# A change to a kernel

A Trainium2 kernel in raw Bass. Each change is traced through the code before it is run; then its result is given, and at the end why.

## The inputs

From the reference program:

~~~python
kernel_name = 'mk_decoder_preln_d2_seqx_r8_d2a8e2'
~~~

The reference program's inputs, by name, type and shape:

~~~text
x: float32 [16, 128, 128]
ctx_512: float32 [16, 120, 64]
L0_attn_W_in: float32 [128, 512]
L0_attn_W_delta: float32 [256, 256]
L0_attn_b_delta: float32 [256]
L0_attn_W_B: float32 [256, 16]
L0_attn_W_C: float32 [256, 16]
L0_attn_A_log: float32 [256, 16]
L0_attn_D_param: float32 [256]
L0_attn_W_out: float32 [256, 128]
L0_xattn_Wq: float32 [128, 128]
L0_xattn_bq: float32 [128]
L0_xattn_Wk: float32 [64, 128]
L0_xattn_bk: float32 [128]
L0_xattn_Wv: float32 [64, 128]
L0_xattn_bv: float32 [128]
L0_ffn_w_router: float32 [128, 8]
L0_ffn_w1: float32 [8, 128, 256]
L0_ffn_w3: float32 [8, 128, 256]
L0_ffn_w2: float32 [8, 256, 128]
L0_ffn_sw1: float32 [128, 256]
L0_ffn_sw3: float32 [128, 256]
L0_ffn_sw2: float32 [256, 128]
L1_attn_omega: float32 [1, 1, 256]
L1_attn_Win: float32 [512, 128]
L1_attn_Wl: float32 [256, 256]
L1_attn_bl: float32 [256]
L1_attn_Wv: float32 [256, 256]
L1_attn_bv: float32 [256]
L1_attn_Wout: float32 [128, 256]
L1_xattn_Wq: float32 [128, 128]
L1_xattn_bq: float32 [128]
L1_xattn_Wk: float32 [64, 128]
L1_xattn_bk: float32 [128]
L1_xattn_Wv: float32 [64, 128]
L1_xattn_bv: float32 [128]
L1_xattn_Wo: float32 [128, 128]
L1_xattn_bo: float32 [128]
L1_ffn_gate_wi: float32 [128, 512]
L1_ffn_gate_bi: float32 [512]
L1_ffn_gate_wo: float32 [512, 128]
L1_ffn_gate_bo: float32 [128]
L1_ffn_exp_wi: float32 [8, 128, 512]
L1_ffn_exp_bi: float32 [8, 512]
L1_ffn_exp_wo: float32 [8, 512, 128]
L1_ffn_exp_bo: float32 [8, 128]
~~~

## The kernel

This version passes the check below. Parts that the changes do not touch are left out, as marked.

~~~python
import numpy as np
import concourse.bass as bass
from concourse import mybir
from contextlib import ExitStack
F32 = mybir.dt.float32
BF16 = mybir.dt.bfloat16
ALU = mybir.AluOpType
ACT = mybir.ActivationFunctionType
AX = mybir.AxisListType
P = 128
B, T, D = 16, 128, 128
N = B * T
GB = 4
NG = B // GB
GT = GB * T
DI = 256
HI = DI // P
NS = 16
LK, DC = 120, 64
E = 8
H0 = 256
M0 = H0 // P
H1 = 512
M1 = H1 // P
NH, DK = 16, 8
HQ = 4
EPS = 1e-5
SELU_L = 1.0507009873554805
SELU_A = 1.6732632423543772
SELU_LA = SELU_L * SELU_A
NLN = 6
def decoder_program(nc, a, out):
    with ExitStack() as ctx:
        def sb(name, shape, dt=F32):
            return ctx.enter_context(nc.sbuf_tensor(name, shape, dt))
        def sem(name):
            return ctx.enter_context(nc.semaphore(name))
        ps = ctx.enter_context(nc.psum_tensor("ps", [P, 8, GT], F32))
        X = sb("X", [P, B, D])
        LN = sb("LN", [P, 2, N])
        xn = LN[:, 0, :].rearrange("p (b d) -> p b d", b=B)
        xnT = LN[:, 1, :]
        G = sb("G", [P, 6, HI, N])
        R = sb("R", [P, 4, 2, 2 * GT])
# ... lines 45 to 49 left out
        ones = sb("ones", [P, P])
# ... lines 51 to 55 left out
        diagD = sb("diagD", [P, HI, P])
        router = sb("router", [P, 6, B, E])
        cw0 = sb("cw0", [P, B, E + 1])
        cw1 = sb("cw1", [P, B, E])
        small = sb("small", [P, 4, B])
        coef = sb("coef", [P, 4, HI])
        bq1 = sb("bq1", [P, 1])
        ebs = sb("ebs", [P, E + 1, M1])
        mrec = sb("mrec", [P, HI, B])
        prec = sb("prec", [P, HI, B])
        rrec = sb("rrec", [P, HI, B])
        w = {}
        for name, shape in (
            ("W_in", [P, 4, P]), ("W_delta", [P, HI, DI]), ("b_delta", [P, HI]), ("W_BC", [P, HI, 2 * NS]),
            ("A_log", [P, HI, NS]), ("D_param", [P, HI]), ("W_out", [P, HI, D]),
# ... lines 71 to 82 left out
        S = {}
        for name in (
# ... lines 85 to 88 left out
            "diag_ready", "b_bcast", "c_bcast", "decay", "b_copied", "drive", "scanned", "hc", "y_acc", "y_gated", "a_out", "a_res",
            "q_mm", "q_ev", "k_mm", "k_ev", "v_mm", "v_ev", "sc_mm", "sc_max", "sc_exp", "pt_mm", "pt_ev", "pv_mm", "pv_res",
            "rt_mm", "rt_sub", "rt_exp", "rt_cw", "up_mm", "silu0", "hid0", "down0", "res0",
            "xz_mm", "xz_ev", "lv_mm", "lv_ev", "lam_done", "sq_done", "vv_mm", "w_done", "r_prod", "r_dot", "r_h",
            "g1_ready", "d_out", "d_res",
            "hq_mm", "hq_ev", "hk_mm", "hk_ev", "hv_mm", "hv_ev", "hs_mm", "hs_sub", "hs_exp", "ht_mm", "ht_ev", "ho_mm",
            "ho_norm", "hoT_mm", "hoT_ev", "hw_mm", "hw_res",
            "gu_mm", "g_act", "g_hid", "gl_mm", "gl_cw", "wt_mm", "wt_ev", "eb_mm", "eb_res",
# ... lines 97 to 100 left out
            def __init__(self, eng, s):
                self.eng, self.s, self.n = eng, s, 0
            def __call__(self, ins):
                self.n += 1
                ins.then_inc(self.s, 1)
                self.eng.wait_ge(self.s, self.n)
        block = ctx.enter_context(nc.Block())
        gcols = lambda g: slice(g * GT, (g + 1) * GT)
        gb = lambda g: slice(g * GB, (g + 1) * GB)
        GBUF = lambda i: G[:, i, :, :]
# ... lines 111 to 116 left out
        Bsb = R[:, 3, :, 0:GT]
# ... lines 118 to 125 left out
        gl = G[:, 3, 0, :].rearrange("p (b d) -> p b d", b=B)
        top = G[:, 3, 1, 0:B * 8].rearrange("p (b k) -> p b k", b=B)
        cwT = G[0:E, 5, 1, :].rearrange("p (b t) -> p b t", b=B)
        xi, z1, lam, vv, bb, ww = (GBUF(i) for i in range(6))
        sq = LN
        q1T = G[:, 0, 0, :]
        kb = G[:, 1:3, :, :].rearrange("p g h n -> p (g h n)")[:, 0:B * HQ * LK].rearrange(
# ... lines 133 to 142 left out
        def bank(i, n=1):
            return ps[:, i:i + n, :]
        @block.sync
        def _(sp):
            for g in range(NG):
                sp.dma_start(X[:, gb(g), :], a["x"].rearrange("b t d -> t b d")[:, gb(g), :]).then_inc(S["x_in"], 16)
            half = lambda ap: ap.rearrange("(k p) n -> p k n", p=P)
            row = lambda ap: ap.rearrange("(o n) -> o n", o=1)
            tiles = lambda ap: ap.rearrange("p (m n) -> p m n", n=P)
            def load(s, pairs):
                for name, src in pairs:
                    sp.dma_start(w[name][:], src).then_inc(S[s], 16)
            load("w_mamba", (("W_in", tiles(a["W_in"])), ("W_delta", half(a["W_delta"])), ("b_delta", a["b_delta"]),
                             ("W_BC", half(a["W_BC"])), ("A_log", half(a["A_log"])), ("D_param", a["D_param"]),
                             ("W_out", half(a["W_out"])), ("omega", a["omega"])))
            load("w_ctx", (("ctxT", a["ctxT"]), ("Wq0", a["Wq0"]), ("bq0", a["bq0"]), ("Wk0", a["Wk0"]),
                           ("Wv0", a["Wv0"]), ("router0", a["router0"])))
            load("w_lru", (("Win1", tiles(a["Win1"])), ("Wl", half(a["Wl"])), ("bl", a["bl"]),
                           ("Wv", half(a["Wv"])), ("bv", a["bv"]), ("Wout1", half(a["Wout1"]))))
            load("w_att", (("Wq1", a["Wq1"]), ("bq1", a["bq1"]), ("Wk1", a["Wk1"]), ("Wv1", a["Wv1"]),
                           ("Wo1", a["Wo1"]), ("bo1", row(a["bo1"]))))
            load("w_gate", (("gate_wi", tiles(a["gate_wi"])), ("gate_bi", a["gate_bi"]),
                            ("gate_wo", half(a["gate_wo"])), ("gate_bo", row(a["gate_bo"])),
                            ("exp_bi", a["exp_bi"]), ("exp_bo", a["exp_bo"])))
            def expert0(slot, s, w1, w3, w2):
                sp.dma_start(ew0[:, slot, 0, :], w1).then_inc(S[s], 16)
                sp.dma_start(ew0[:, slot, 1, :], w3).then_inc(S[s], 16)
                sp.dma_start(ew0[:, slot, 2, :].rearrange("p (m n) -> p m n", m=M0), half(w2)).then_inc(S[s], 16)
            expert0(0, "w_e0a", a["w1"][0], a["w3"][0], a["w2"][0])
            expert0(1, "w_e0b", a["w1"][1], a["w3"][1], a["w2"][1])
            for e in range(2, E + 1):
                sp.wait_ge(S["down0"], NG * (e - 1))
                if e < E:
                    expert0(e % 2, "w_e0b" if e % 2 else "w_e0a", a["w1"][e], a["w3"][e], a["w2"][e])
                else:
                    expert0(0, "w_e0a", a["sw1"], a["sw3"], a["sw2"])
            def expert1(slot, s, e):
                sp.dma_start(ew1[:, slot, 0, :], a["exp_wi"][e]).then_inc(S[s], 16)
                sp.dma_start(ew1[:, slot, 1, :].rearrange("p (m n) -> p m n", m=M1), half(a["exp_wo"][e])).then_inc(S[s], 16)
            sp.wait_ge(S["y_gated"], NG)
            for e in range(E):
                if e >= 2:
                    sp.wait_ge(S["down1"], NG * (e - 1))
                expert1(e % 2, "w_e1b" if e % 2 else "w_e1a", e)
            for g in range(NG):
                sp.wait_ge(S["res1"], NG * (E - 1) + g + 1)
                sp.dma_start(out.rearrange("b t d -> t b d")[:, gb(g), :], X[:, gb(g), :]).then_inc(S["out_sent"], 16)
            sp.wait_ge(S["out_sent"], 16 * NG)
        @block.gpsimd
        def _(pool):
            step = Chain(pool, S["pool_step"])
            gp = nc.gpsimd
            def rstd_of_ln(i):
                pool.wait_ge(S["ln_stats"], i + 1)
                gp.tensor_tensor(rstd[:], small[:, 0, :], mhalf[:], ALU.pow).then_inc(S["ln_rstd"], 1)
            gp.memset(mhalf[:], -0.5)
            step(gp.memset(ident[:], 0.0))
            step(gp.affine_select(out=ident[:], in_=ident[:], compare_op=ALU.not_equal, fill=1.0, base=0,
                                  pattern=[[-1, P]], channel_multiplier=1))
            gp.memset(ones[:], 1.0)
            step(gp.memset(sel[:], 0.0))
            for k in range(3):
                part = sel[32 * k:32 * k + 32, :, :]
                step(gp.affine_select(out=part, in_=part, compare_op=ALU.not_equal, fill=1.0, base=0,
                                      pattern=[[-1, 32], [0, P]], channel_multiplier=1))
            gp.memset(tri[:], 1.0)
            gp.memset(cw0[:], 1.0)
            step(gp.memset(hmask[:], 1.0))
            step(gp.affine_select(out=tri[:], in_=tri[:], compare_op=ALU.is_gt, fill=0.0, base=0,
                                  pattern=[[1, E], [-1, E]], channel_multiplier=0))
            for r in range(P // 32):
                part = hmask[32 * r:32 * r + 32, :]
                step(gp.affine_select(out=part, in_=part, compare_op=ALU.is_ge, fill=0.0, base=0,
                                      pattern=[[-DK, HQ]], channel_multiplier=1))
                step(gp.affine_select(out=part, in_=part, compare_op=ALU.is_ge, fill=0.0, base=DK - 1,
                                      pattern=[[DK, HQ]], channel_multiplier=-1))
            gp.memset(rstd[:], 0.0).then_inc(S["const"], 1)
            rstd_of_ln(0)
            for g in range(NG):
                pool.wait_ge(S["dl_done"], 2 * g + 2)
                for n in range(NS):
                    i, j = g * NS + n, n % 2
                    pool.wait_ge(S["b_copied"], i + 1)
                    if i >= 2:
                        pool.wait_ge(S["scanned"], i - 1)
                    gp.tensor_tensor(
                        dBu[:, j, :].rearrange("p (h n) -> p h n", h=HI), duT[:, :, gcols(g)],
                        Bsb[:, j:j + 1, :].broadcast_to([P, HI, GT]), ALU.mult).then_inc(S["drive"], 1)
            for i in range(1, NLN):
                rstd_of_ln(i)
        @block.scalar
        def _(act):
            sc = nc.scalar
            step = Chain(act, S["act_step"])
            def xnT_copy(i):
                for g in range(NG):
                    act.wait_ge(S["ln_tr"], i * NG + g + 1)
                    sc.copy(xnT[:, gcols(g)], bank(g)[:, 0, :]).then_inc(S["ln_xnT"], 1)
            act.wait_ge(S["w_mamba"], 16 * 8)
            step(sc.activation(negA[:].rearrange("p h n -> p (h n)"), w["A_log"][:].rearrange("p h n -> p (h n)"), ACT.Exp))
            step(sc.mul(negA[:].rearrange("p h n -> p (h n)"), negA[:].rearrange("p h n -> p (h n)"), -1.0))
            xnT_copy(0)
            for g in range(NG):
                for m in range(4):
                    act.wait_ge(S["in_mm"], 4 * g + m + 1)
                    dst = uT if m < HI else zT
                    sc.activation(dst[:, m % HI, gcols(g)], bank(4 + m)[:, 0, :], ACT.Silu).then_inc(S["in_silu"], 1)
            for g in range(NG):
                for m in range(HI):
                    act.wait_ge(S["dl_mm"], HI * g + m + 1)
                    sc.activation(tmpT[:, m, gcols(g)], bank(2 * (g % 2) + m)[:, 0, :], ACT.Abs,
                                  bias=w["b_delta"][:, m:m + 1]).then_inc(S["dl_abs"], 1)
            act.wait_ge(S["dl_abs"], HI * NG)
            step(sc.activation(tmpT[:], tmpT[:], ACT.Exp, scale=-1.0))
            sc.activation(tmpT[:], tmpT[:], ACT.Ln, bias=1.0).then_inc(S["dl_ln"], 1)
            for g in range(NG):
                act.wait_ge(S["dl_done"], 2 * g + 1)
                for n in range(NS):
                    i, j = g * NS + n, n % 2
                    if i >= 2:
                        act.wait_ge(S["scanned"], i - 1)
                    for m in range(HI):
                        sc.activation(
                            bank(2 * j + m)[:, 0, :].rearrange("p (b t) -> p b t", b=GB)[:, :, 1:T],
                            dT[:, m, gcols(g)].rearrange("p (b t) -> p b t", b=GB)[:, :, 1:T], ACT.Exp,
                            scale=negA[:, m, n:n + 1]).then_inc(S["decay"], 1)
                    act.wait_ge(S["b_bcast"], i + 1)
                    if i >= 2:
                        act.wait_ge(S["drive"], i - 1)
                    sc.copy(Bsb[:, j, :], bank(4)[:, 0, :]).then_inc(S["b_copied"], 1)
            xnT_copy(1)
            for g in range(NG):
                act.wait_ge(S["q_mm"], g + 1)
                sc.activation(qT[:, gcols(g)], bank(4 + g)[:, 0, :], ACT.Identity, bias=w["bq0"][:, 0:1]).then_inc(S["q_ev"], 1)
            for g in range(NG):
                act.wait_ge(S["v_mm"], g + 1)
                sc.copy(vS[0:LK, gb(g), :], bank(4 + g)[0:LK, 0, :].rearrange("p (b d) -> p b d", b=GB)).then_inc(S["v_ev"], 1)
            for g in range(NG):
                act.wait_ge(S["sc_max"], g + 1)
# ... lines 282 to 286 left out
            act.wait_ge(S["rt_sub"], 1)
            sc.activation(router[:, 1, :, :], router[:, 0, :, :], ACT.Exp).then_inc(S["rt_exp"], 1)
            for i in range((E + 1) * NG):
                for m in range(M0):
                    k = M0 * i + m
                    act.wait_ge(S["up_mm"], k + 1)
                    if i >= 2:
                        act.wait_ge(S["hid0"], k + 1 - 2 * M0)
                    sc.activation(sh[:, i % 2, m * GT:(m + 1) * GT], bank(m)[:, 0, :], ACT.Silu).then_inc(S["silu0"], 1)
            xnT_copy(3)
            for g in range(NG):
                for m in range(4):
                    act.wait_ge(S["xz_mm"], 4 * g + m + 1)
                    dst = xi if m < HI else z1
                    sc.activation(dst[:, m % HI, gcols(g)], bank(4 + m)[:, 0, :], ACT.Copy if m < HI else ACT.Silu)\
                        .then_inc(S["xz_ev"], 1)
            for g in range(NG):
                for m in range(4):
                    act.wait_ge(S["lv_mm"], 4 * g + m + 1)
                    if m < HI:
                        sc.activation(lam[:, m, gcols(g)], bank(m)[:, 0, :], ACT.Sigmoid,
                                      bias=w["bl"][:, m:m + 1]).then_inc(S["lv_ev"], 1)
                    else:
                        sc.activation(vv[:, m - HI, gcols(g)], bank(m)[:, 0, :], ACT.Identity,
                                      bias=w["bv"][:, m - HI:m - HI + 1]).then_inc(S["lv_ev"], 1)
            step(sc.activation(coef[:, 1, :], w["omega"][:], ACT.Abs))
            step(sc.activation(coef[:, 1, :], coef[:, 1, :], ACT.Exp, scale=-1.0))
            sc.activation(coef[:, 1, :], coef[:, 1, :], ACT.Ln, bias=1.0).then_inc(S["omega_ln"], 1)
            act.wait_ge(S["coef_done"], 1)
            act.wait_ge(S["lv_ev"], 4 * NG)
            for m in range(HI):
                sc.activation(lam[:, m, :], lam[:, m, :], ACT.Exp, scale=coef[:, 2, m:m + 1]).then_inc(S["lam_done"], 1)
            xnT_copy(4)
            for g in range(NG):
                act.wait_ge(S["hq_mm"], g + 1)
                sc.activation(q1T[:, gcols(g)], bank(4 + g)[:, 0, :], ACT.Identity, bias=w["bq1"][:, 0:1]).then_inc(S["hq_ev"], 1)
            for g in range(NG):
                act.wait_ge(S["hv_mm"], g + 1)
                sc.copy(va[0:LK, gb(g), :, 0:DK],
                        bank(4 + g)[0:LK, 0, :].rearrange("p (b h d) -> p b h d", b=GB, h=NH)).then_inc(S["hv_ev"], 1)
            def head_out_copy(b):
                act.wait_ge(S["hoT_mm"], b + 1)
                if b >= 1:
                    act.wait_ge(S["hw_mm"], b)
                sc.copy(o1T, bank(7)[:, 0, 0:P]).then_inc(S["hoT_ev"], 1)
            for b in range(B):
                for q in range(2):
# ... lines 334 to 336 left out
                    sc.activation(e1[:, 8 * q:8 * q + 8, :], p1[:, 8 * q:8 * q + 8, :], ACT.Exp,
                                  scale=float(DK) ** -0.5).then_inc(S["hs_exp"], 1)
                for q in range(2):
                    act.wait_ge(S["ht_mm"], 2 * b + q + 1)
# ... lines 341 to 347 left out
            xnT_copy(5)
            def selu(i, slot, banks, lin_bias, exp_bias, mm_s, act_s):
                for m in range(M1):
                    act.wait_ge(S[mm_s], M1 * i + m + 1)
                    sc.activation(G[:, 0, slot, m * GT:(m + 1) * GT], banks[:, m, :], ACT.Exp, bias=exp_bias[m])
                    sc.activation(G[:, 1, slot, m * GT:(m + 1) * GT], banks[:, m, :], ACT.Relu, bias=lin_bias[m],
                                  scale=SELU_L).then_inc(S[act_s], 1)
            act.wait_ge(S["coef_sp"], 1)
            for g in range(NG):
# ... lines 357 to 368 left out
        def _(dve):
            v = nc.vector
            step = Chain(dve, S["dve_step"])
            def layer_norm(i):
                for b in range(B):
                    v.bn_stats(stats[:, b, :], X[:, b, :]) if b < B - 1 else step(v.bn_stats(stats[:, b, :], X[:, b, :]))
                for b in range(B):
                    v.bn_aggr(mv[:, b, :], stats[:, b, :]) if b < B - 1 else step(v.bn_aggr(mv[:, b, :], stats[:, b, :]))
                v.tensor_scalar(small[:, 0, :], mv[:, :, 1], EPS, None, ALU.add).then_inc(S["ln_stats"], 1)
                dve.wait_ge(S["ln_rstd"], i + 1)
                for b in range(B):
                    ins = v.tensor_scalar(xn[:, b, :], X[:, b, :], mv[:, b, 0:1], rstd[:, b:b + 1], ALU.subtract, ALU.mult)
                    if b % GB == GB - 1:
                        ins.then_inc(S["ln_xn"], 1)
# ... lines 383 to 459 left out
            for g in range(NG):
                dve.wait_ge(S["pv_mm"], g + 1)
                for b in range(GB):
                    bi = g * GB + b
                    v.scalar_tensor_tensor(X[:, bi, :], bank(g)[:, 0, b * D:(b + 1) * D], small[:, 3, bi:bi + 1], X[:, bi, :],
                                           ALU.mult, ALU.add).then_inc(S["pv_res"], 1)
            dve.wait_ge(S["pv_res"], B)
            layer_norm(2)
            dve.wait_ge(S["rt_mm"], 1)
            lg = bank(7)[:, 0, 0:B * E].rearrange("p (b e) -> p b e", b=B)
            step(v.tensor_reduce(small[:, 1, :], lg, AX.X, ALU.max))
            v.tensor_tensor(router[:, 0], lg, small[:, 1, :].unsqueeze(2).broadcast_to([P, B, E]), ALU.subtract).then_inc(S["rt_sub"], 1)
            dve.wait_ge(S["rt_exp"], 1)
            choose(router[:, 1], cw0[:, :, 0:E]).then_inc(S["rt_cw"], 1)
            dve.wait_ge(S["rt_cw"], 1)
            def add_expert(i, cw, e, dn, rs):
                g = i % NG
                dve.wait_ge(S[dn], i + 1)
                for b in range(GB):
                    bi = g * GB + b
                    ins = v.scalar_tensor_tensor(X[:, bi, :], bank(4 + i % 2)[:, 0, b * D:(b + 1) * D], cw[:, bi, e:e + 1],
                                                 X[:, bi, :], ALU.mult, ALU.add)
                ins.then_inc(S[rs], 1)
# ... lines 483 to 497 left out
            dve.wait_ge(S["omega_ln"], 1)
            step(v.tensor_tensor(coef[:, 3, :], coef[:, 0, :], coef[:, 1, :], ALU.add))
            v.tensor_scalar(coef[:, 2, :], coef[:, 3, :], -8.0, None, ALU.mult).then_inc(S["coef_done"], 1)
            dve.wait_ge(S["lv_ev"], 4 * NG)
            for m in range(HI):
                v.tensor_tensor(sq[:, m, :], vv[:, m, :], vv[:, m, :], ALU.mult).then_inc(S["sq_done"], 1)
            for m in range(HI):
                dve.wait_ge(S["lam_done"], m + 1)
                step(v.tensor_scalar(bb[:, m, :], lam[:, m, :], -1.0, 1.0, ALU.mult, ALU.add))
                step(v.tensor_tensor(bb[:, m, :], bb[:, m, :], xi[:, m, :], ALU.mult))
            for g in range(NG):
                dve.wait_ge(S["vv_mm"], g + 1)
                dve.wait_ge(S["vv_mm"], NG)
                step(v.reciprocal(LN[:, 0, gcols(g)], bank(g)[:, 0, :]))
                step(v.scalar_tensor_tensor(ww[:, :, gcols(g)], vv[:, :, gcols(g)], -2.0,
                                            LN[:, 0:1, gcols(g)].broadcast_to([P, HI, GT]), ALU.mult, ALU.mult))
                step(v.tensor_tensor(ww[:, :, gcols(g)], ww[:, :, gcols(g)], lam[:, :, gcols(g)], ALU.mult))
            at = lambda buf, t: buf.rearrange("p h (b t) -> p h b t", b=B)[:, :, :, bass.ds(t, 1)].rearrange("p h b o -> p h (b o)")
            pdot = bank(4)[:, :, 0:B].broadcast_to([P, HI, B])
            n0 = step.n
            with dve.Fori(1, T) as t:
                k = t * 5
                v.tensor_tensor(mrec[:], at(vv, t), at(xi, t - 1), ALU.mult).then_inc(S["r_prod"], 1)
                v.tensor_tensor(prec[:], at(lam, t), at(xi, t - 1), ALU.mult).then_inc(S["r_h"], 1)
                dve.wait_ge(S["r_h"], t * 4 - 3)
                v.tensor_tensor(prec[:], prec[:], at(bb, t), ALU.add).then_inc(S["r_h"], 1)
                dve.wait_ge(S["r_dot"], t)
                v.tensor_tensor(rrec[:], at(ww, t), pdot, ALU.mult).then_inc(S["r_h"], 1)
                dve.wait_ge(S["r_h"], t * 4 - 1)
                v.tensor_tensor(at(xi, t), rrec[:], prec[:], ALU.add).then_inc(S["r_h"], 1)
                dve.wait_ge(S["r_h"], t * 4)
            for g in range(NG):
                v.tensor_tensor(bb[:, :, gcols(g)], xi[:, :, gcols(g)], z1[:, :, gcols(g)], ALU.mult).then_inc(S["g1_ready"], 1)
            for g in range(NG):
                dve.wait_ge(S["d_out"], g + 1)
                v.tensor_tensor(X[:, gb(g), :], X[:, gb(g), :], bank(g)[:, 0, :].rearrange("p (b d) -> p b d", b=GB),
                                ALU.add).then_inc(S["d_res"], 1)
            dve.wait_ge(S["d_res"], NG)
            layer_norm(4)
            for g in range(NG):
# ... lines 538 to 541 left out
            for j in range(HQ):
                v.tensor_scalar(kb[:, :, j, :], k1T[:], hmask[:, j:j + 1], None, ALU.mult).then_inc(S["hk_ev"], 1)
            for b in range(B + 2):
                if b < B:
# ... lines 546 to 557 left out
                if 1 <= b <= B:
# ... lines 559 to 563 left out
                    v.tensor_tensor(o1.rearrange("p (h d) -> p h d", h=NH), po[:, :, 0:DK],
                                    o1r.unsqueeze(2).broadcast_to([P, NH, DK]), ALU.mult).then_inc(S["ho_norm"], 1)
                if b >= 2:
                    c = b - 2
                    dve.wait_ge(S["hw_mm"], c + 1)
                    v.tensor_tensor(X[:, c, :], X[:, c, :], bank(7)[:, 0, P:2 * P], ALU.add).then_inc(S["hw_res"], 1)
            dve.wait_ge(S["hw_res"], B)
            layer_norm(5)
# ... lines 572 to 574 left out
            def selu_sum(i, slot, a_s, h_s):
                dve.wait_ge(S[a_s], M1 * (i + 1))
                step(v.tensor_scalar(G[:, 0, slot, :], G[:, 0, slot, :], 1.0, 1.0, ALU.min, ALU.subtract))
                v.scalar_tensor_tensor(G[:, 2, slot, :], G[:, 0, slot, :], SELU_LA, G[:, 1, slot, :], ALU.mult,
                                       ALU.add).then_inc(S[h_s], 1)
# ... lines 580 to 620 left out
        def _(pe):
            mm = nc.tensor.matmul
            def transpose_xn(i):
                for g in range(NG):
                    pe.wait_ge(S["ln_xn"], i * NG + g + 1)
                    for b in range(GB):
                        ins = nc.tensor.transpose(bank(g)[:, 0, b * T:(b + 1) * T], xn[:, g * GB + b, :], ident[:])
                    ins.then_inc(S["ln_tr"], 1)
            def down(i, ks, lhs, rhs, o, width=D):
                for b in range(GB):
                    for k in range(ks):
                        ins = mm(bank(o)[:, 0, b * width:(b + 1) * width], lhs(k, b), rhs(k), start=k == 0, stop=k == ks - 1)
                return ins
# ... lines 634 to 659 left out
            def broadcast(bank_i, r, g, s):
                mm(bank(bank_i)[:, 0, :], sel[:, r, :], bc3[:, gcols(g)],
                   start=True, stop=True).then_inc(S[s], 1)
            def b_ahead(n, g, i):
                pe.wait_ge(S["b_copied"], i + 2)
                broadcast(4, n, g, "b_bcast")
            def c_row(n, g, i):
                pe.wait_ge(S["hc"], i)
                broadcast(5, n + NS, g, "c_bcast")
            def y_sum(i, j, last=False):
                pe.wait_ge(S["hc"], i + 1)
                for m in range(HI):
                    ins = mm(bank(6 + m)[:, 0, :], ident[:], hC[:, j, m * GT:(m + 1) * GT], start=False, stop=last,
                             skip_group_check=True)
                ins.then_inc(S["y_acc"], 1)
# ... lines 675 to 733 left out
            for i in range((E + 1) * NG + 1):
                e, g = divmod(i, NG)
                if i < (E + 1) * NG:
                    if g == 0:
                        pe.wait_ge(S["w_e0b" if e % 2 else "w_e0a"], 48 * (e // 2 + 1))
                    for m in range(M0):
                        if i:
# ... lines 741 to 746 left out
                if i >= 1:
# ... lines 748 to 752 left out
                    down(c, M0, lambda k, b: hidr[:, c % 2, k * GT + b * T:k * GT + (b + 1) * T],
                         lambda k: ew0[:, sl, 2, k * D:(k + 1) * D], 4 + c % 2).then_inc(S["down0"], 1)
            transpose_xn(3)
            pe.wait_ge(S["w_lru"], 16 * 6)
            for g in range(NG):
                pe.wait_ge(S["ln_xnT"], 3 * NG + g + 1)
                for m in range(4):
                    if g:
                        pe.wait_ge(S["xz_ev"], 4 * g - 3 + m)
                    mm(bank(4 + m)[:, 0, :], w["Win1"][:, m, :], xnT[:, gcols(g)], start=True, stop=True).then_inc(S["xz_mm"], 1)
            for g in range(NG):
                pe.wait_ge(S["xz_ev"], 4 * g + 4)
                for m in range(4):
                    if g:
                        pe.wait_ge(S["lv_ev"], 4 * g - 3 + m)
                    wt = w["Wl"] if m < HI else w["Wv"]
                    for k in range(HI):
                        ins = mm(bank(m)[:, 0, :], wt[:, k, (m % HI) * P:(m % HI + 1) * P], xi[:, k, gcols(g)],
                                 start=k == 0, stop=k == HI - 1)
                    ins.then_inc(S["lv_mm"], 1)
            pe.wait_ge(S["sq_done"], HI)
            for g in range(NG):
                for k in range(HI):
                    ins = mm(bank(g)[:, 0, :], ones[:], sq[:, k, gcols(g)], start=k == 0, stop=k == HI - 1)
                ins.then_inc(S["vv_mm"], 1)
            with pe.Fori(1, T) as t:
                pe.wait_ge(S["r_prod"], t)
                mm(bank(4)[:, 0, 0:B], ones[:], mrec[:, 0, :], start=True, stop=False)
                mm(bank(4)[:, 0, 0:B], ones[:], mrec[:, 1, :], start=False, stop=True).then_inc(S["r_dot"], 1)
            for g in range(NG):
                pe.wait_ge(S["g1_ready"], g + 1)
                down(g, HI, lambda k, b: bb[:, k, (g * GB + b) * T:(g * GB + b + 1) * T], lambda k: w["Wout1"][:, k, :], g)\
                    .then_inc(S["d_out"], 1)
            transpose_xn(4)
            pe.wait_ge(S["w_att"], 16 * 6)
            for g in range(NG):
                pe.wait_ge(S["ln_xnT"], 4 * NG + g + 1)
                mm(bank(4 + g)[:, 0, :], w["Wq1"][:], xnT[:, gcols(g)], start=True, stop=True).then_inc(S["hq_mm"], 1)
            for g in range(NG):
                mm(bank(g)[:, 0, 0:GB * LK], w["Wk1"][:], w["ctxT"][:, gb(g), :].rearrange("p b k -> p (b k)"),
                   start=True, stop=True).then_inc(S["hk_mm"], 1)
            for g in range(NG):
                pe.wait_ge(S["hq_ev"], g + 1)
# ... lines 796 to 798 left out
            def head_scores(b, q):
                for r in range(2 * q, 2 * q + 2):
                    rows = slice(32 * r, 32 * r + 32)
                    ins = mm(bank(r)[:, 0, 0:HQ * LK], q1T[rows, b * T:(b + 1) * T],
                             kb[rows, b, :, :].rearrange("p j k -> p (j k)"), start=True, stop=True)
                ins.then_inc(S["hs_mm"], 1)
            def head_out_transpose(b):
                pe.wait_ge(S["ho_norm"], b + 1)
                if b:
                    pe.wait_ge(S["hw_res"], b)
                nc.tensor.transpose(bank(7)[:, 0, 0:P], o1, ident[:]).then_inc(S["hoT_mm"], 1)
            def head_out(b):
                pe.wait_ge(S["hoT_ev"], b + 1)
                mm(bank(7)[:, 0, P:2 * P], o1T, w["Wo1"][:], start=True, stop=False)
                mm(bank(7)[:, 0, P:2 * P], ones[0:1, :], w["bo1"][:], start=False, stop=True).then_inc(S["hw_mm"], 1)
            pe.wait_ge(S["hk_ev"], NG + 1 + HQ)
            head_scores(0, 0)
# ... lines 816 to 841 left out
            def logits(g):
                pe.wait_ge(S["g_hid"], g + 1)
                for b in range(GB):
                    o = bank(4 + g)[:, 0, b * D:(b + 1) * D]
                    for m in range(M1):
                        mm(o, G[:, 2, g % 2, m * GT + b * T:m * GT + (b + 1) * T], w["gate_wo"][:, m, :], start=m == 0, stop=False)
                    ins = mm(o, ones[0:1, :], w["gate_bo"][:], start=False, stop=True)
                ins.then_inc(S["gl_mm"], 1)
# ... lines 850 to 891 left out
def kernel(**inputs):
# ... lines 893 to 896 left out
    I = {k: _np.asarray(v) for k, v in inputs.items()}
# ... lines 898 to 913 left out
    for name, src in (("Win1", "Win"), ("Wl", "Wl"), ("Wv", "Wv"), ("Wout1", "Wout")):
# ... lines 915 to 922 left out
    for name, v in lay.items():
        v = _np.ascontiguousarray(v)
        arrays[f"in_{name}_dram"] = v
        args[name] = nc.dram_tensor(f"in_{name}_dram", v.shape, _mybir.dt.from_np(v.dtype), kind="ExternalInput").ap()
    res = nc.dram_tensor("out_0_dram", (B, T, D), F32, kind="ExternalOutput").ap()
# ... lines 928 to 931 left out
~~~

## The check

Each version is built for the chip and then run in the instruction-level simulator with its race detector on. The run must end, and the outputs must be finite and agree with the reference within bounds. A version can fail by a data race, a semaphore race, a deadlock, NaN or inf, wrong values, a read of memory that it has not written, or a refusal by the build. The simulator fills memory that was never written with NaN and refuses most reads of bytes that still belong to an earlier tile. The race detector takes semaphore waits and drains, with what follows from them, as order. Queue order serves between TensorE's matmuls and transposes, except in the row-tile case below; on another engine it does not order a compute instruction's write after an earlier compute instruction's read, whatever the distance. It also counts as data races, when nothing orders them, two engines on one PSUM bank and 32-partition quadrant, reads included; two matmuls from different row tiles of one tiling mode into one bank and quadrant; and two Pool instructions in which different Q7 cores both read or both write the same 16 partitions, the cores being counted from each operand's start partition. A wait on an engine's compute instruction covers its earlier compute instructions. Most reads of SBUF or PSUM bytes last written under another tensor's name are refused, padding included.

## Change 1, to the kernel above

~~~diff
--- before.py
+++ after.py
@@ -29,6 +29,7 @@
 SELU_A = 1.6732632423543772
 SELU_LA = SELU_L * SELU_A
 NLN = 6
+UR = 8
 def decoder_program(nc, a, out):
     with ExitStack() as ctx:
         def sb(name, shape, dt=F32):
@@ -59,11 +60,13 @@
         cw1 = sb("cw1", [P, B, E])
         small = sb("small", [P, 4, B])
         coef = sb("coef", [P, 4, HI])
-        bq1 = sb("bq1", [P, 1])
         ebs = sb("ebs", [P, E + 1, M1])
-        mrec = sb("mrec", [P, HI, B])
-        prec = sb("prec", [P, HI, B])
+        nones = diagD[:, 0, :]
+        lm = sb("lm", [P, 2, 2, HI, B])
+        grec = sb("grec", [P, 2, HI, B])
         rrec = sb("rrec", [P, HI, B])
+        sdot = sb("sdot", [P, B])
+        acc = sb("acc", [P, B])
         w = {}
         for name, shape in (
             ("W_in", [P, 4, P]), ("W_delta", [P, HI, DI]), ("b_delta", [P, HI]), ("W_BC", [P, HI, 2 * NS]),
@@ -89,8 +92,8 @@
             "diag_ready", "b_bcast", "c_bcast", "decay", "b_copied", "drive", "scanned", "hc", "y_acc", "y_gated", "a_out", "a_res",
             "q_mm", "q_ev", "k_mm", "k_ev", "v_mm", "v_ev", "sc_mm", "sc_max", "sc_exp", "pt_mm", "pt_ev", "pv_mm", "pv_res",
             "rt_mm", "rt_sub", "rt_exp", "rt_cw", "up_mm", "silu0", "hid0", "down0", "res0",
-            "xz_mm", "xz_ev", "lv_mm", "lv_ev", "lam_done", "sq_done", "vv_mm", "w_done", "r_prod", "r_dot", "r_h",
-            "g1_ready", "d_out", "d_res",
+            "xz_mm", "xz_ev", "l_mm", "l_ev", "v2_mm", "v2_ev", "lam_done", "z_silu", "sq_done", "vv_mm", "vv_read", "nb_done",
+            "w_done", "dots_in", "vl_done", "r_dot", "r_s", "r_r", "r_acc", "r_g", "r_h", "r_lm", "g1_ready", "d_out", "d_res",
             "hq_mm", "hq_ev", "hk_mm", "hk_ev", "hv_mm", "hv_ev", "hs_mm", "hs_sub", "hs_exp", "ht_mm", "ht_ev", "ho_mm",
             "ho_norm", "hoT_mm", "hoT_ev", "hw_mm", "hw_res",
             "gu_mm", "g_act", "g_hid", "gl_mm", "gl_cw", "wt_mm", "wt_ev", "eb_mm", "eb_res",
@@ -126,7 +129,11 @@
         gl = G[:, 3, 0, :].rearrange("p (b d) -> p b d", b=B)
         top = G[:, 3, 1, 0:B * 8].rearrange("p (b k) -> p b k", b=B)
         cwT = G[0:E, 5, 1, :].rearrange("p (b t) -> p b t", b=B)
-        xi, z1, lam, vv, bb, ww = (GBUF(i) for i in range(6))
+        xi, z1, lam, vv, nb, ww = (GBUF(i) for i in range(6))
+        vb = LN[:]
+        vw = R[:, 1:3, :, :].rearrange("p h s n -> p h (s n)")
+        rvv = R[:, 3, :, :].rearrange("p s n -> p (s n)")
+        col = lambda t, k: (t - k % 4) * (B // 4)
         sq = LN
         q1T = G[:, 0, 0, :]
         kb = G[:, 1:3, :, :].rearrange("p g h n -> p (g h n)")[:, 0:B * HQ * LK].rearrange(
@@ -228,7 +235,28 @@
                     gp.tensor_tensor(
                         dBu[:, j, :].rearrange("p (h n) -> p h n", h=HI), duT[:, :, gcols(g)],
                         Bsb[:, j:j + 1, :].broadcast_to([P, HI, GT]), ALU.mult).then_inc(S["drive"], 1)
-            for i in range(1, NLN):
+            step(gp.memset(nones[:], -1.0))
+            for i in range(1, 4):
+                rstd_of_ln(i)
+            tok = lambda buf, g: buf[:, :, gcols(g)].rearrange("p h (b t) -> p h b t", b=GB)
+            for g in range(NG):
+                for buf, src, ready in ((vb, nb, "vv_read"), (vw, ww, "w_done")):
+                    pool.wait_ge(S[ready], g + 1)
+                    if buf is vb:
+                        pool.wait_ge(S["nb_done"], g + 1)
+                    gp.memset(tok(buf, g)[:, :, :, 0:1], 0.0)
+                    gp.tensor_tensor(tok(buf, g)[:, :, :, 1:T], tok(vv, g)[:, :, :, 1:T], tok(src, g)[:, :, :, 0:T - 1],
+                                     ALU.mult).then_inc(S["dots_in"], 1)
+            at = lambda buf, t: buf.rearrange("p h (b t) -> p h b t", b=B)[:, :, :, bass.ds(t, 1)].rearrange("p h b o -> p h (b o)")
+            def add_drive(t, k):
+                pool.wait_ge(S["r_lm"], t)
+                gp.tensor_tensor(grec[:, k % 2], lm[:, (k - 1) % 2, 0], at(nb, t), ALU.subtract).then_inc(S["r_g"], 1)
+            with pool.Fori(0, T - 2 * UR + 1, UR) as t0:
+                for k in range(1, UR + 1):
+                    add_drive(t0 + k, k)
+            for t in range(T - UR + 1, T):
+                add_drive(t, t % UR)
+            for i in range(4, NLN):
                 rstd_of_ln(i)
         @block.scalar
         def _(act):
@@ -255,10 +283,18 @@
             act.wait_ge(S["dl_abs"], HI * NG)
             step(sc.activation(tmpT[:], tmpT[:], ACT.Exp, scale=-1.0))
             sc.activation(tmpT[:], tmpT[:], ACT.Ln, bias=1.0).then_inc(S["dl_ln"], 1)
+            def b_copy(i):
+                act.wait_ge(S["b_bcast"], i + 1)
+                if i >= 2:
+                    act.wait_ge(S["drive"], i - 1)
+                sc.copy(Bsb[:, i % 2, :], bank(4)[:, 0, :]).then_inc(S["b_copied"], 1)
+            b_copy(0)
             for g in range(NG):
                 act.wait_ge(S["dl_done"], 2 * g + 1)
                 for n in range(NS):
                     i, j = g * NS + n, n % 2
+                    if i + 1 < NG * NS:
+                        b_copy(i + 1)
                     if i >= 2:
                         act.wait_ge(S["scanned"], i - 1)
                     for m in range(HI):
@@ -266,10 +302,6 @@
                             bank(2 * j + m)[:, 0, :].rearrange("p (b t) -> p b t", b=GB)[:, :, 1:T],
                             dT[:, m, gcols(g)].rearrange("p (b t) -> p b t", b=GB)[:, :, 1:T], ACT.Exp,
                             scale=negA[:, m, n:n + 1]).then_inc(S["decay"], 1)
-                    act.wait_ge(S["b_bcast"], i + 1)
-                    if i >= 2:
-                        act.wait_ge(S["drive"], i - 1)
-                    sc.copy(Bsb[:, j, :], bank(4)[:, 0, :]).then_inc(S["b_copied"], 1)
             xnT_copy(1)
             for g in range(NG):
                 act.wait_ge(S["q_mm"], g + 1)
@@ -293,29 +325,29 @@
                     if i >= 2:
                         act.wait_ge(S["hid0"], k + 1 - 2 * M0)
                     sc.activation(sh[:, i % 2, m * GT:(m + 1) * GT], bank(m)[:, 0, :], ACT.Silu).then_inc(S["silu0"], 1)
-            xnT_copy(3)
-            for g in range(NG):
-                for m in range(4):
-                    act.wait_ge(S["xz_mm"], 4 * g + m + 1)
-                    dst = xi if m < HI else z1
-                    sc.activation(dst[:, m % HI, gcols(g)], bank(4 + m)[:, 0, :], ACT.Copy if m < HI else ACT.Silu)\
-                        .then_inc(S["xz_ev"], 1)
-            for g in range(NG):
-                for m in range(4):
-                    act.wait_ge(S["lv_mm"], 4 * g + m + 1)
-                    if m < HI:
-                        sc.activation(lam[:, m, gcols(g)], bank(m)[:, 0, :], ACT.Sigmoid,
-                                      bias=w["bl"][:, m:m + 1]).then_inc(S["lv_ev"], 1)
-                    else:
-                        sc.activation(vv[:, m - HI, gcols(g)], bank(m)[:, 0, :], ACT.Identity,
-                                      bias=w["bv"][:, m - HI:m - HI + 1]).then_inc(S["lv_ev"], 1)
             step(sc.activation(coef[:, 1, :], w["omega"][:], ACT.Abs))
             step(sc.activation(coef[:, 1, :], coef[:, 1, :], ACT.Exp, scale=-1.0))
             sc.activation(coef[:, 1, :], coef[:, 1, :], ACT.Ln, bias=1.0).then_inc(S["omega_ln"], 1)
+            xnT_copy(3)
             act.wait_ge(S["coef_done"], 1)
-            act.wait_ge(S["lv_ev"], 4 * NG)
+            def xz_copy(g):
+                for m in range(4):
+                    act.wait_ge(S["xz_mm"], 4 * g + m + 1)
+                    sc.copy((xi if m < HI else z1)[:, m % HI, gcols(g)], bank(4 + m)[:, 0, :]).then_inc(S["xz_ev"], 1)
+            xz_copy(0)
+            for g in range(NG):
+                if g + 1 < NG:
+                    xz_copy(g + 1)
+                for m in range(HI):
+                    act.wait_ge(S["l_mm"], HI * g + m + 1)
+                    sc.activation(lam[:, m, gcols(g)], bank(m)[:, 0, :], ACT.Sigmoid, bias=w["bl"][:, m:m + 1])\
+                        .then_inc(S["l_ev"], 1)
+                for m in range(HI):
+                    act.wait_ge(S["l_ev"], HI * g + m + 1)
+                    sc.activation(lam[:, m, gcols(g)], lam[:, m, gcols(g)], ACT.Exp, scale=coef[:, 2, m:m + 1])\
+                        .then_inc(S["lam_done"], 1)
             for m in range(HI):
-                sc.activation(lam[:, m, :], lam[:, m, :], ACT.Exp, scale=coef[:, 2, m:m + 1]).then_inc(S["lam_done"], 1)
+                sc.activation(z1[:, m, :], z1[:, m, :], ACT.Silu).then_inc(S["z_silu"], 1)
             xnT_copy(4)
             for g in range(NG):
                 act.wait_ge(S["hq_mm"], g + 1)
@@ -498,36 +530,68 @@
             dve.wait_ge(S["omega_ln"], 1)
             step(v.tensor_tensor(coef[:, 3, :], coef[:, 0, :], coef[:, 1, :], ALU.add))
             v.tensor_scalar(coef[:, 2, :], coef[:, 3, :], -8.0, None, ALU.mult).then_inc(S["coef_done"], 1)
-            dve.wait_ge(S["lv_ev"], 4 * NG)
-            for m in range(HI):
-                v.tensor_tensor(sq[:, m, :], vv[:, m, :], vv[:, m, :], ALU.mult).then_inc(S["sq_done"], 1)
-            for m in range(HI):
-                dve.wait_ge(S["lam_done"], m + 1)
-                step(v.tensor_scalar(bb[:, m, :], lam[:, m, :], -1.0, 1.0, ALU.mult, ALU.add))
-                step(v.tensor_tensor(bb[:, m, :], bb[:, m, :], xi[:, m, :], ALU.mult))
-            for g in range(NG):
+            tok = lambda buf, g: buf[:, :, gcols(g)].rearrange("p h (b t) -> p h b t", b=GB)
+            def v_and_square(g):
+                for m in range(HI):
+                    dve.wait_ge(S["v2_mm"], HI * g + m + 1)
+                    v.tensor_scalar(vv[:, m, gcols(g)], bank(2 - 2 * m)[:, 0, :], w["bv"][:, m:m + 1], None, ALU.add)\
+                        .then_inc(S["v2_ev"], 1)
+                dve.wait_ge(S["v2_ev"], HI * (g + 1))
+                v.tensor_tensor(sq[:, :, gcols(g)], vv[:, :, gcols(g)], vv[:, :, gcols(g)], ALU.mult).then_inc(S["sq_done"], 1)
+            v_and_square(0)
+            for g in range(NG):
+                dve.wait_ge(S["lam_done"], HI * (g + 1))
+                step(v.memset(tok(lam, g)[:, :, :, 0:1], 0.0))
+                v.scalar_tensor_tensor(nb[:, :, gcols(g)], lam[:, :, gcols(g)], 1.0, xi[:, :, gcols(g)], ALU.subtract,
+                                       ALU.mult).then_inc(S["nb_done"], 1)
+                if g + 1 < NG:
+                    v_and_square(g + 1)
                 dve.wait_ge(S["vv_mm"], g + 1)
-                dve.wait_ge(S["vv_mm"], NG)
-                step(v.reciprocal(LN[:, 0, gcols(g)], bank(g)[:, 0, :]))
+                ins = v.reciprocal(rvv[:, gcols(g)], bank(3)[:, 0, :])
+                ins.then_inc(S["vv_read"], 1)
+                dve.wait_ge(S["vv_read"], g + 1)
                 step(v.scalar_tensor_tensor(ww[:, :, gcols(g)], vv[:, :, gcols(g)], -2.0,
-                                            LN[:, 0:1, gcols(g)].broadcast_to([P, HI, GT]), ALU.mult, ALU.mult))
-                step(v.tensor_tensor(ww[:, :, gcols(g)], ww[:, :, gcols(g)], lam[:, :, gcols(g)], ALU.mult))
+                                            rvv[:, gcols(g)].unsqueeze(1).broadcast_to([P, HI, GT]), ALU.mult, ALU.mult))
+                v.tensor_tensor(ww[:, :, gcols(g)], ww[:, :, gcols(g)], lam[:, :, gcols(g)], ALU.mult).then_inc(S["w_done"], 1)
+            for g in range(NG):
+                dve.wait_ge(S["dots_in"], 2 * (g + 1))
+                v.tensor_tensor(tok(vv, g)[:, :, :, 0:T - 1], tok(vv, g)[:, :, :, 1:T], tok(lam, g)[:, :, :, 0:T - 1],
+                                ALU.mult).then_inc(S["vl_done"], 1)
             at = lambda buf, t: buf.rearrange("p h (b t) -> p h b t", b=B)[:, :, :, bass.ds(t, 1)].rearrange("p h b o -> p h (b o)")
-            pdot = bank(4)[:, :, 0:B].broadcast_to([P, HI, B])
-            n0 = step.n
-            with dve.Fori(1, T) as t:
-                k = t * 5
-                v.tensor_tensor(mrec[:], at(vv, t), at(xi, t - 1), ALU.mult).then_inc(S["r_prod"], 1)
-                v.tensor_tensor(prec[:], at(lam, t), at(xi, t - 1), ALU.mult).then_inc(S["r_h"], 1)
-                dve.wait_ge(S["r_h"], t * 4 - 3)
-                v.tensor_tensor(prec[:], prec[:], at(bb, t), ALU.add).then_inc(S["r_h"], 1)
+            lamvl = G[:, 2:4, :, :]
+            def to_next(t, k):
+                src = lamvl.rearrange("p i h (b t) -> p i h b t", b=B)[:, :, :, :, bass.ds(t + 1, 1)]
+                h = at(xi, t).unsqueeze(1).broadcast_to([P, 2, HI, B])
+                return v.tensor_tensor(lm[:, k % 2], src.rearrange("p i h b o -> p i h (b o)"), h, ALU.mult)
+            def advance(t, k, last=False):
+                slot = lambda first: ps[:, first + k % 4, bass.ds(col(t, k), B)]
                 dve.wait_ge(S["r_dot"], t)
-                v.tensor_tensor(rrec[:], at(ww, t), pdot, ALU.mult).then_inc(S["r_h"], 1)
-                dve.wait_ge(S["r_h"], t * 4 - 1)
-                v.tensor_tensor(at(xi, t), rrec[:], prec[:], ALU.add).then_inc(S["r_h"], 1)
-                dve.wait_ge(S["r_h"], t * 4)
-            for g in range(NG):
-                v.tensor_tensor(bb[:, :, gcols(g)], xi[:, :, gcols(g)], z1[:, :, gcols(g)], ALU.mult).then_inc(S["g1_ready"], 1)
+                v.tensor_tensor(sdot[:], slot(0), acc[:], ALU.add).then_inc(S["r_s"], 1)
+                dve.wait_ge(S["r_s"], t)
+                v.tensor_tensor(rrec[:], at(ww, t), sdot[:].unsqueeze(1).broadcast_to([P, HI, B]), ALU.mult)\
+                    .then_inc(S["r_r"], 1)
+                if not last:
+                    nxt = ps[:, 4 + (k + 1) % 4, bass.ds(col(t + 1, k + 1), B)]
+                    v.tensor_tensor(acc[:], nxt, sdot[:], ALU.mult).then_inc(S["r_acc"], 1)
+                dve.wait_ge(S["r_r"], t)
+                dve.wait_ge(S["r_g"], t)
+                v.tensor_tensor(at(xi, t), rrec[:], grec[:, k % 2], ALU.add).then_inc(S["r_h"], 1)
+                if not last:
+                    dve.wait_ge(S["r_h"], t)
+                    to_next(t, k).then_inc(S["r_lm"], 1)
+                    dve.wait_ge(S["r_acc"], t)
+            dve.wait_ge(S["vl_done"], NG)
+            step(v.memset(acc[:], 0.0))
+            to_next(0, 0).then_inc(S["r_lm"], 1)
+            with dve.Fori(0, T - 2 * UR + 1, UR) as t0:
+                for k in range(1, UR + 1):
+                    advance(t0 + k, k)
+            for t in range(T - UR + 1, T):
+                advance(t, t % UR, last=t == T - 1)
+            dve.wait_ge(S["r_h"], T - 1)
+            dve.wait_ge(S["z_silu"], HI)
+            for g in range(NG):
+                v.tensor_tensor(nb[:, :, gcols(g)], xi[:, :, gcols(g)], z1[:, :, gcols(g)], ALU.mult).then_inc(S["g1_ready"], 1)
             for g in range(NG):
                 dve.wait_ge(S["d_out"], g + 1)
                 v.tensor_tensor(X[:, gb(g), :], X[:, gb(g), :], bank(g)[:, 0, :].rearrange("p (b d) -> p b d", b=GB),
@@ -754,34 +818,56 @@
                          lambda k: ew0[:, sl, 2, k * D:(k + 1) * D], 4 + c % 2).then_inc(S["down0"], 1)
             transpose_xn(3)
             pe.wait_ge(S["w_lru"], 16 * 6)
-            for g in range(NG):
+            def xz(g):
                 pe.wait_ge(S["ln_xnT"], 3 * NG + g + 1)
                 for m in range(4):
                     if g:
                         pe.wait_ge(S["xz_ev"], 4 * g - 3 + m)
                     mm(bank(4 + m)[:, 0, :], w["Win1"][:, m, :], xnT[:, gcols(g)], start=True, stop=True).then_inc(S["xz_mm"], 1)
-            for g in range(NG):
-                pe.wait_ge(S["xz_ev"], 4 * g + 4)
-                for m in range(4):
-                    if g:
-                        pe.wait_ge(S["lv_ev"], 4 * g - 3 + m)
-                    wt = w["Wl"] if m < HI else w["Wv"]
+            def lam_or_v(g, wt, banks, done, freed):
+                for m in range(HI):
+                    if freed[m][1] > 0:
+                        pe.wait_ge(S[freed[m][0]], freed[m][1])
                     for k in range(HI):
-                        ins = mm(bank(m)[:, 0, :], wt[:, k, (m % HI) * P:(m % HI + 1) * P], xi[:, k, gcols(g)],
+                        ins = mm(bank(banks[m])[:, 0, :], wt[:, k, m * P:(m + 1) * P], xi[:, k, gcols(g)],
                                  start=k == 0, stop=k == HI - 1)
-                    ins.then_inc(S["lv_mm"], 1)
-            pe.wait_ge(S["sq_done"], HI)
-            for g in range(NG):
+                    ins.then_inc(S[done], 1)
+            def v_dot_v(g):
+                pe.wait_ge(S["sq_done"], g + 1)
+                if g:
+                    pe.wait_ge(S["vv_read"], g)
                 for k in range(HI):
-                    ins = mm(bank(g)[:, 0, :], ones[:], sq[:, k, gcols(g)], start=k == 0, stop=k == HI - 1)
+                    ins = mm(bank(3)[:, 0, :], ones[:], sq[:, k, gcols(g)], start=k == 0, stop=k == HI - 1)
                 ins.then_inc(S["vv_mm"], 1)
-            with pe.Fori(1, T) as t:
-                pe.wait_ge(S["r_prod"], t)
-                mm(bank(4)[:, 0, 0:B], ones[:], mrec[:, 0, :], start=True, stop=False)
-                mm(bank(4)[:, 0, 0:B], ones[:], mrec[:, 1, :], start=False, stop=True).then_inc(S["r_dot"], 1)
+            xz(0)
+            for g in range(NG):
+                if g + 1 < NG:
+                    xz(g + 1)
+                pe.wait_ge(S["xz_ev"], 4 * g + HI)
+                lam_or_v(g, w["Wl"], (0, 1), "l_mm", (("v2_ev", HI * g), ("l_ev", HI * g)))
+                lam_or_v(g, w["Wv"], (2, 0), "v2_mm", (("v2_ev", HI * g - 1), ("l_ev", HI * g + 1)))
+                v_dot_v(g)
+            pe.wait_ge(S["dots_in"], 2 * NG)
+            for first, lhs, buf in ((0, nones, vb), (4, ones, vw)):
+                for r in range(4):
+                    for k in range(HI):
+                        rhs = buf[:, k, :].rearrange("p (b c r) -> p r c b", b=B, r=4)[:, r]
+                        ins = mm(bank(first + r)[:, 0, :].rearrange("p (c b) -> p c b", b=B), lhs[:], rhs, start=k == 0, stop=k == HI - 1)
+            ins.then_inc(S["r_dot"], 1)
+            def dot(t, k):
+                pe.wait_ge(S["r_lm"], t - 1)
+                for h in range(HI):
+                    ins = mm(ps[:, k % 4, bass.ds(col(t, k), B)], ones[:], lm[:, k % 2, 1, h, :], start=False, stop=h == HI - 1,
+                             skip_group_check=True)
+                ins.then_inc(S["r_dot"], 1)
+            with pe.Fori(0, T - 2 * UR + 1, UR) as t0:
+                for k in range(2, UR + 2):
+                    dot(t0 + k, k)
+            for t in range(T - UR + 2, T):
+                dot(t, t % UR)
             for g in range(NG):
                 pe.wait_ge(S["g1_ready"], g + 1)
-                down(g, HI, lambda k, b: bb[:, k, (g * GB + b) * T:(g * GB + b + 1) * T], lambda k: w["Wout1"][:, k, :], g)\
+                down(g, HI, lambda k, b: nb[:, k, (g * GB + b) * T:(g * GB + b + 1) * T], lambda k: w["Wout1"][:, k, :], g)\
                     .then_inc(S["d_out"], 1)
             transpose_xn(4)
             pe.wait_ge(S["w_att"], 16 * 6)
~~~

### Trace

1. Hunks in order.
 - Constant `UR = 8`.
 - Buffers: `bq1`, `mrec`, `prec` go; `nones = diagD[:, 0, :]`, `lm`, `grec`, `sdot`, `acc` come.
 - Semaphore names: `lv_mm`, `lv_ev`, `r_prod` go; `l_mm`, `l_ev`, `v2_mm`, `v2_ev`, `z_silu`, `vv_read`, `nb_done`, `dots_in`, `vl_done`, `r_s`, `r_r`, `r_acc`, `r_g`, `r_lm` come.
 - Views: `bb` becomes `nb`; `vb` is LN; `vw` is R[1:3]; `rvv` is R[3]; `col`.
 - Pool: memset of `nones`, LN 1..3, shifted products, `add_drive`, LN 4..5.
 - ScalarE: `b_copy` one ahead; the LRU evacuation is regrouped.
 - VectorE: v, nb, ww, vl, then the recurrence unrolled by 8.
 - TensorE: `xz`, `lam_or_v`, `v_dot_v`, bulk dots in all eight banks, `dot`.

2. Space. `lm` is 2·2·2·16·4 = 512 bytes, `grec` 256, `sdot` and `acc` 64 each: 896. Removed: `bq1` 4, `mrec` and `prec` 128 each. Growth is about 640 bytes, small. `w["bq1"]` is separate from the removed `bq1`.

3. `nones` shares `diagD`. The pool writes it after its last `drive`, under the name diagD. Who reads diagD then? It is presumably the D-skip matmul operand, in TensorE's mamba part (lines 675-733 left out), announced by `diag_ready`. The memset follows the pool's own `drive` for i=63, which waited `b_copied` 64, hence `b_bcast` 64. TensorE's `b_ahead` for 63 is issued after earlier work; `y_sum` uses `start=False`, so a diagD matmul opens the bank before it, per group. For g=3 that opening would be at n=0, long before row 63's broadcast. A wait on an engine's compute instruction covers its earlier compute instructions, so the read is covered if the opening is at the group's start. The `start=False` in every `y_sum` supports that. VectorE's write of diagD precedes through `diag_ready`. Later uses of diagD are not visible.

4. `b_copy` ahead. ScalarE now runs b_copy(0), then b_copy(1), decay 0, b_copy(2), decay 1, and so on. b_copy(i+1) waits `b_bcast` i+2 and `drive` i. TensorE's `b_ahead(n,g,i)` waits `b_copied` i+2 and then broadcasts, so it sends row i+2, with rows 0 and 1 having a prologue in left-out lines. Row 1 must wait `b_copied` 1, which b_copy(0) supplies. When is b_ahead(i) issued? Perhaps in the loop around `c_row` and `y_sum`, which wait `hc`. b_copy(i+1) needs row i+1, sent by b_ahead at i-1. If TensorE waits `hc` i (c_row i) or `hc` i-1 (y_sum i-2) before that, `hc` i-1 needs scan i-2, needing decay i-2 and drive i-2. Before b_copy(i+1) ScalarE has done decay i-1. The pool's `drive` i is index i-1, needing `b_copied` i, already done, and `scanned` i-2. So no loop forms unless TensorE waits on `hc` of step i; the loop body is left out.

 Before group 0, b_copy(0) is ahead of `dl_done`; bank 4 for row 0 is written by TensorE, and `bc3` precedes it. At a group's start b_copy(16) runs before `dl_done` of the next group? b_copy(i+1) at i=15 is in group 0 before decay 15; it needs `b_bcast` 17, row 16, sent at i=14. Previously row 16's copy came after `dl_done` 3. If TensorE's broadcast of row 16 depends only on `b_copied`, this goes through. Bsb[j] is reused after `drive` i-1, matching slot i%2. `drive` for i=16 waits `dl_done` 4 in the pool; VectorE issues that after group 0's scans or before, and decay 15 stands behind b_copy(16), which waits only `b_bcast` 17 and `drive` 15. It closes.

5. Pool LN order. Rstd 1..3 then products, then 4..5: layer_norm(3) comes before the LRU, layer_norm(4) after. Matches.

6. LRU front. Does `coef_done` deadlock? ScalarE issues `omega_ln` before xnT_copy(3); VectorE reaches its wait after layer_norm(3) (left out lines likely hold it) and before that xnT_copy waits `ln_tr`, satisfied by layer_norm(3). No cycle. `coef[:, 0]` stays as before; `coef[:, 1]` written earlier, touched only by step-chained work.

 xz(g) for g≥1 waits `xz_ev` 4g-3+m: bank 4+m freed. For g=0, banks 4, 5 last read by add_expert; transpose_xn(3) waits LN, hence all residuals; 6, 7 older. Fine.

 lam: g=0 banks 0, 1 were read by xnT_copy(3); xz(1) waits `ln_xnT` 14 only, covering banks 0 and 1. `pe.wait_ge(xz_ev, 2)`: xi ready; xz_copy(0) runs after xnT_copy(3) entirely, so `xz_ev` covers ScalarE's reads of banks 0 to 3. Good. V at g=0: bank 2 with wait (v2_ev,-1) skipped, bank 0 waits `l_ev` 1. g=1: Wl m=0, bank 0 waits `v2_ev` 2 (m=1 read of bank 0). m=1, bank 1 waits `l_ev` 2. V m=0, bank 2 waits `v2_ev` 1; m=1 waits `l_ev` 3. Right. bank(2-2m) gives 2 and 0: matches. Bank 3 waits `vv_read` g. 

7. SBUF races in the front. `sq` = LN; xn (LN[:,0]) read by transpose (TensorE, `ln_tr` → `ln_xnT` → ...), and xnT (LN[:,1]) is read by xz. v_and_square(0) writes LN[:, :, gcols(0)] after `v2_mm` 1 and 2. TensorE's v2_mm follows xz(0) and xz(1), so gcols(0) is covered. v_and_square(1) follows `v2_mm` 4, after xz(2): covered. xn reads all precede xz. Good. ScalarE's xnT writes precede by `ln_xnT`.

 `lam` memset at t=0 after `lam_done`; nb at t=0 = (0-1)·xi = -xi, so xi0 stays as initial state? Formerly the loop began at t=1 with xi(0)=raw xi. Now xi(0) raw is still the state; nb only stands in -b. Good: b=(1-lam)xi, nb=-b.

 nb reads xi: `lam_done` implies xi copied (ScalarE order, xz_copy(g) earlier, semaphore covers). nb buffer is G[4], ww G[5], vv G[3]; their earlier uses are before layer_norm(3).

 rvv = R[:,3], vw = R[:,1:3]: R holds mamba/Bsb buffers; their reads precede. The pool's write of vw after `w_done`, from VectorE after, is covered. If ew0 lay in R, DMA writes were waited by TensorE, also covered.

8. Shifted products. `vb` at group g overwrites LN gcols(g) after `vv_read` g+1, which follows `vv_mm` g+1, reading sq. vb[t] = v[t]·nb[t-1], zero at t=0. `gp.memset` and tensor_tensor write disjoint columns. Does the product read `vv` while VectorE writes it? v_and_square of other groups touches other columns. VectorE's in-place shift `vv[0:T-1] = vv[1:T]·lam[0:T-1]` waits `dots_in` 2(g+1), both products done. This reads ahead of its own writes in one instruction: source vv starts one element above the destination. The Trainium skill's VectorE page warns of overlap where 2×_2P engages, and says `tensor_tensor` has no 2-port mode; fp32 is 1×, so an ascending stream is right. The destination is written after the read of the same elements. lam[0]=0 so vl for step 1 is zero; vl stored at index t is v[t+1]·lam[t]. vv at T-1 stays.

9. Algebra. h[t]=lam[t]h[t-1]+b[t]+w[t]·(v[t]·h[t-1]). to_next(t) reads index t+1 in lam and vl: lm0=lam[t+1]h[t], lm1=vl[t+1]·h[t]=v[t+2]lam[t+1]h[t]. dot(t) with lm of step t-2: v[t]·lam[t-1]h[t-2], plus bank k%4: nones·vb[t] = v[t]·b[t-1]. Then acc = (v[t]·w[t-1])·s[t-1] from bank 4+. Sum is v[t]·h[t-1]. At t=1: h[0]=xi0, vb[1]=v[1]·nb[0]=-v[1]xi0, times -1 gives v[1]·h0. acc=0. Right. At t=2 lm from to_next(0): lam[1]h0, right. But does vw[t]=v[t]·ww[t-1] at t=1 contain lam[0]=0: acc unused there. Good.

 dot index: waits `r_lm` t-1; to_next(t-2) is the (t-1)th increment; slot (t-2)%2 = k%2. Good. `add_drive` reads lm[(k-1)%2] after `r_lm` t. Good.

10. Recurrence counts. to_next at t=T-2=126 reads index 127 of vl (stale but lm1 unused): finite, vv[127]. last=True skips T-1. Loops: Fori(0,113,8) gives 0..112, 15 trips, t 1..120; tail 121..127. dot: 2..121, tail 122..127. `r_dot` total 1+126=127. In the tail k=t%8: same parity mod 4. Fine.

 PSUM banks. dot(t+1) writes bank (t+1)%4 while VectorE reads bank t%4 and 4+(t+1)%4. dot(t+1) waits `r_lm` t (to_next(t-1)), so concurrent with advance(t), bank t%4: different. dot(t+2) waits to_next(t); advance(t)'s PSUM reads preceded. Bank (t+1)%4 is read only after `r_dot` t+1. dot(t+1) vs VectorE's earlier read of bank (t+1)%4 at t-3: ordered. Good.

 col: (t-k%4)·4; t = 4c+r gives c·16. Right. With t0 multiple of 8, k=9: k%4=1, t-1. Right. The `at` with bass.ds works as before.

 has_written: bulk start=True for k=0 over the whole bank, then accumulate start=False: bit set, adds. Good.

11. Buffer WAR. lm[k%2] written by to_next(t): read earlier by dot(t) (lm of t-2) and add_drive(t-1). advance(t) waited `r_dot` t and `r_g` t; both cover. grec[k%2]: add_drive(t+2) waits `r_lm` t+2, after advance(t+1), whose `r_h` follows advance(t)'s read. sdot written at t+1 while rrec's (r_r t waited) and acc's reads (r_acc t waited) done. acc at t reads: written at t after `r_s` t, which covers the acc read. rrec write at t+1 versus `r_h` t read: waited before to_next. lm write versus earlier own writes fine. The xi write at(xi,t): former readers? nb read it, earlier and semaphored. TensorE's lam_or_v read xi, covered by `r_dot`.

 First `to_next(0)` reads lam and vv after `vl_done` NG; lam[1:] by `lam_done`. The lam memset is step-waited. Bulk PSUM banks 4..7 last read by ScalarE xz_ev; TensorE waited only `xz_ev` up to 14 for g=3, yet `l_ev`... `dots_in` 8 follows `nb_done` 4, `lam_done` 8, after all xz copies. Banks 0..3 likewise through `w_done`/`vv_read`. z1 Silu in SBUF only. Banks 0, 2 last VectorE reads precede. Good.

12. After the loop: nb rewritten by VectorE; pool reads nb in add_drive(127), covered by `r_g` 127 before `r_h` 127. The gate waits `z_silu` 2. TensorE's `down(g,...)` into bank g after `g1_ready`, after all VectorE reads. transpose_xn(4) writes after. xn writes LN[:,0] while vb read by bulk dots: covered by `r_dot`. vw's R region has no later users.

13. Weighing: numerics at t=0 and overlap close. The riskiest new access is the shifted in-place product on `vv`, closed by `dots_in` and 1× streaming; the left-out mamba loop around `b_ahead` and diagD's readers leaves some doubt. A pass is forecast.

Verdict before the run: it passes the check (chance of passing: 75 in 100).

### Result

The version passed the check.

## Why change 1 passed

A near version produced NaN or inf:

~~~text
NonfiniteError: rrec has 16 nonfinite elements, 0.390625%
~~~

From that version to this one:

~~~diff
--- before.py
+++ after.py
@@ -535,5 +535,5 @@
                 for m in range(HI):
                     dve.wait_ge(S["v2_mm"], HI * g + m + 1)
-                    v.tensor_scalar(vv[:, m, gcols(g)], bank(2 + m)[:, 0, :], w["bv"][:, m:m + 1], None, ALU.add)\
+                    v.tensor_scalar(vv[:, m, gcols(g)], bank(2 - 2 * m)[:, 0, :], w["bv"][:, m:m + 1], None, ALU.add)\
                         .then_inc(S["v2_ev"], 1)
                 dve.wait_ge(S["v2_ev"], HI * (g + 1))
@@ -825,10 +825,10 @@
                         pe.wait_ge(S["xz_ev"], 4 * g - 3 + m)
                     mm(bank(4 + m)[:, 0, :], w["Win1"][:, m, :], xnT[:, gcols(g)], start=True, stop=True).then_inc(S["xz_mm"], 1)
-            def lam_or_v(g, wt, first, done, freed):
+            def lam_or_v(g, wt, banks, done, freed):
                 for m in range(HI):
-                    if g:
-                        pe.wait_ge(S[freed], HI * (g - 1) + m + 1)
+                    if freed[m][1] > 0:
+                        pe.wait_ge(S[freed[m][0]], freed[m][1])
                     for k in range(HI):
-                        ins = mm(bank(first + m)[:, 0, :], wt[:, k, m * P:(m + 1) * P], xi[:, k, gcols(g)],
+                        ins = mm(bank(banks[m])[:, 0, :], wt[:, k, m * P:(m + 1) * P], xi[:, k, gcols(g)],
                                  start=k == 0, stop=k == HI - 1)
                     ins.then_inc(S[done], 1)
@@ -845,6 +845,6 @@
                     xz(g + 1)
                 pe.wait_ge(S["xz_ev"], 4 * g + HI)
-                lam_or_v(g, w["Wl"], 0, "l_mm", "l_ev")
-                lam_or_v(g, w["Wv"], 2, "v2_mm", "v2_ev")
+                lam_or_v(g, w["Wl"], (0, 1), "l_mm", (("v2_ev", HI * g), ("l_ev", HI * g)))
+                lam_or_v(g, w["Wv"], (2, 0), "v2_mm", (("v2_ev", HI * g - 1), ("l_ev", HI * g + 1)))
                 v_dot_v(g)
             pe.wait_ge(S["dots_in"], 2 * NG)
~~~

The place where it could most easily have broken is PSUM bank 3. `v_dot_v(g)` puts v·v there, and VectorE reads it with `v.reciprocal(rvv[:, gcols(g)], bank(3)[:, 0, :])`, but only after `v_and_square(g + 1)`. That call first waits for both V matmuls of group g+1.

The near version sent V's m=1 half to `bank(first + m)` with first 2, so to bank 3, and `freed` named only `v2_ev`. The wait for group g+1 asked only that VectorE had copied the earlier V half; nothing held the matmul until `vv_read`. So for g = 0, 1, 2 the reciprocal necessarily followed the overwrite and inverted group g+1's V m=1 half, before its bias, instead of group g's v·v. The semaphores order this, so it is no race but a wrong value. `ww` is then wrong, and the recurrence likely grew until `rrec` overflowed: 16 of 128·32 = 4096 elements, the message's 0.390625%. The growth path itself is not printed.

In the passing version banks `(2, 0)` and `bank(2 - 2 * m)` leave bank 3 to `v_dot_v`, guarded by `vv_read` g. Bank 0, now shared, is held by `("l_ev", HI * g + 1)` before V and `("v2_ev", HI * g)` before the next lam. The deciding rule comes from the code: a live value that fills its bank keeps that bank until its reader has run.

The trace in hindsight. The forecast was right. Step 6 decided it: it matched `bank(2 - 2 * m)` to banks 2 and 0, recounted the `l_ev` and `v2_ev` waits for g=1, and gave bank 3 the `vv_read` wait. It did not say why V must stay out of bank 3, namely that `v_and_square(g + 1)` precedes the reciprocal; the closing step named the shifted product on `vv` as riskiest instead. Steps 3, 4 and part of 7 rested on left-out lines: the readers of diagD, the loop around `b_ahead`, and what shares R. The pass settles those doubts for the simulator; on a chip they are not run.

To carry over. When a software pipeline issues the next group's producers before the current group's result is read, list which PSUM banks those producers write and check that each bank with an unread result is either left alone or, where the reader's engine does not itself wait for those producers before that read, guarded by a wait that covers the read.
